# A change to a kernel

A Trainium2 kernel in raw Bass. Each change is traced through the code before it is run; then its result is given, and at the end why.

## The kernel

This version passes the check below. Parts that the changes do not touch are left out, as marked.

~~~python
from contextlib import ExitStack
import numpy as np
import concourse.bass as bass
from concourse import mybir
P = 128
F32 = mybir.dt.float32
BF16 = mybir.dt.bfloat16
ALU = mybir.AluOpType
ACT = mybir.ActivationFunctionType
AX = mybir.AxisListType
ds = bass.ds
BANK = 512
# ... lines 13 to 24 left out
def adaln_mamba_moe(nc, t, out, dbg=None):
    B, T, C = t["x"].shape
    KC = C // P
# ... lines 28 to 31 left out
    TAPS = t["conv_w"].shape[1]
    NT = T // P
    NTA = B * NT
    CH = T // BANK
    NE = t["smha_sim"].shape[1]
    HD = t["qkv"].shape[3]
    IM = t["w1"].shape[2]
    KI = IM // P
    QKV = 3 * HD
    SCALE = float(HD) ** -0.5
    TPC = BANK // P
# ... lines 43 to 45 left out
    with ExitStack() as whole:
        in_use = []
        def sem(name):
            in_use.append(nc.alloc_semaphore(name=name))
            return in_use[-1]
# ... lines 51 to 54 left out
        def sb(ctx, name, shape, dt=F32):
            return ctx.enter_context(nc.sbuf_tensor(name, shape, dt))
        def psum(ctx, name, shape, dt=F32):
            return ctx.enter_context(nc.psum_tensor(name, shape, dt))
# ... lines 59 to 64 left out
        ident = sb(whole, "ident", [P, P])
        a_neg = sb(whole, "a_neg", [P, ND, NS])
        simn = sb(whole, "simn", [P, 2, KC, NE])
# ... lines 68 to 70 left out
        st = sb(whole, "st", [P, NTA * 6])
        mean = sb(whole, "mean", [P, NTA])
        rstd = sb(whole, "rstd", [P, NTA])
        ssq = sb(whole, "ssq", [P, NTA])
        rnorm = sb(whole, "rnorm", [P, NTA])
        SA, CA, GA, SB, CB, GB = range(6)
        def tile(buf, i, width=C):
            return buf[:, ds(i * width, width)]
        def variance(then, std, diff, lo, hi):
            _, mean0, cv0, _, mean1, cv1 = (st[:].rearrange("p (t s) -> p s t", s=6)[:, v, lo:hi] for v in range(6))
            then(nc.vector.tensor_tensor(diff[:, lo:hi], mean0, mean1, ALU.subtract))
            then(nc.vector.tensor_tensor(mean[:, lo:hi], mean0, mean1, ALU.add))
            then(nc.vector.tensor_tensor(std[:, lo:hi], cv0, cv1, ALU.add))
            then(nc.vector.scalar_tensor_tensor(out=diff[:, lo:hi], in0=diff[:, lo:hi], scalar=0.25,
                                                in1=diff[:, lo:hi], op0=ALU.mult, op1=ALU.mult))
            then(nc.vector.tensor_scalar_mul(mean[:, lo:hi], mean[:, lo:hi], 0.5))
            then(nc.vector.tensor_scalar(std[:, lo:hi], std[:, lo:hi], 1.0 / C, EPS_LN, ALU.mult, ALU.add))
# ... lines 88 to 98 left out
            std = sb(ph, "std", [P, NTA])
            diff = sb(ph, "diff", [P, NTA])
# ... lines 101 to 188 left out
                def then(ins):
                    step[0] += 1
                    ins.then_inc(u_dve, 1)
                    dve.wait_ge(u_dve, step[0])
# ... lines 193 to 209 left out
        def gate_buffers(ctx, tag, n):
            shapes = {"lg": [P, n, NE], "l2": [P, n, NE], "mask": [P, n, NE], "one": [P, n, NE], "key": [P, n, NE],
                      "rank": [P, NE], "red": [P, 6, n]}
            return {name: sb(ctx, f"{tag}_{name}", shape) for name, shape in shapes.items()}
# ... lines 214 to 241 left out
        def gate_weights(then, which, lo, n, gb):
            l2, mask, red = gb["l2"], gb["mask"], gb["red"]
            out_w = rw[:, which, lo * NE:(lo + n) * NE].rearrange("p (t e) -> p t e", e=NE)
            then(nc.vector.tensor_tensor(l2[:], l2[:], mask[:], ALU.mult))
            then(nc.vector.tensor_reduce(red[:, 3, :], l2[:], AX.X, ALU.add))
            then(nc.vector.reciprocal(red[:, 4, :], red[:, 3, :]))
            then(nc.vector.tensor_tensor(out_w, l2[:], red[:, 4, :].unsqueeze(2).to_broadcast([P, n, NE]), ALU.mult))
        for b in range(B):
            lo = b * NT
            with ExitStack() as seq:
# ... lines 252 to 260 left out
                with ExitStack() as ph:
# ... lines 262 to 272 left out
                    NBR = 2 * TPC
# ... lines 274 to 315 left out
                    def _(pe):
# ... lines 317 to 369 left out
                        def turn_du(v):
# ... lines 371 to 376 left out
                            for j in range(TPC):
                                at = c * BANK + j * P
# ... lines 379 to 420 left out
                    def _(act):
                        def squares(c):
                            for p in range(TPC):
                                i = c * TPC + p
                                act.wait_ge(s_h, i + 1)
                                if i:
                                    act.wait_ge(s_sqn, i)
                                nc.scalar.activation(junk[:], h[c % HR][:, p * C:(p + 1) * C], ACT.Square,
                                                     accum_out=ssq[:, lo + i:lo + i + 1]).then_inc(s_sqn, 1)
# ... lines 430 to 440 left out
                        def keep_in(c):
                            for m in range(ND):
                                at = c * ND + m
# ... lines 444 to 541 left out
                    def _(dve):
                        step = [0]
                        def then(ins):
                            step[0] += 1
                            ins.then_inc(s_v, 1)
                            dve.wait_ge(s_v, step[0])
# ... lines 548 to 579 left out
                        def convolve(c):
                            for pair in range(0, ND, 2):
                                for k in range(TAPS):
                                    for j in range(2):
                                        m, at = pair + j, (c * ND + pair) * TAPS + 2 * k + j
# ... lines 585 to 649 left out
                with ExitStack() as ph:
# ... lines 651 to 666 left out
                    s_cb = [sem(f"z{b}_cb{r}") for r in range(2)]
# ... lines 668 to 778 left out
                    def _(dve):
# ... lines 780 to 782 left out
                        def step(c, n, q):
# ... lines 784 to 797 left out
                with ExitStack() as ph:
# ... lines 799 to 805 left out
                    if b == 0:
                        gsign = sb(ph, "gsign", [P, B, C])
                        gmag = sb(ph, "gmag", [P, B, C])
                        std = sb(ph, "std1", [P, NTA])
                        diff = sb(ph, "diff1", [P, NTA])
# ... lines 811 to 813 left out
                    s_wz, s_wo, s_z, s_zs, s_yt, s_yd, s_yg, s_o, s_x, s_cen, s_h, s_og, s_r, s_v, s_bn, s_var, s_std = (
# ... lines 815 to 828 left out
                    def _(pe):
                        def gate_and_turn(c):
                            for m in range(ND):
# ... lines 832 to 839 left out
                                at = c * ND + m
# ... lines 841 to 875 left out
                    def _(dve):
# ... lines 877 to 922 left out
                        step = [0]
                        def then(ins):
                            step[0] += 1
                            ins.then_inc(s_v, 1)
                            dve.wait_ge(s_v, step[0])
# ... lines 928 to 959 left out
                        if b == 0:
                            dve.wait_ge(s_std, 1)
                            then(nc.vector.reciprocal(rstd[:, NT:NTA], std[:, NT:NTA]))
            retire_semaphores()
        with ExitStack() as ffn:
# ... lines 965 to 984 stand in the diff
                    pst = [psum(pro, f"q_pst{p}", [P, 2, P]) for p in range(2)]
                    psn = psum(pro, "n1_psn", [P, BANK])
                    psl = psum(pro, "n1_psl", [P, BANK])
                    (s_wq, s_vec, s_bn, s_d, s_ve, s_sd, s_c, s_h, s_cn, s_nb, s_sq, s_tr, s_cp, s_lg, s_ga, s_gx,
                     s_rank, s_q, s_comb, s_t, s_a) = (sem("f_" + n) for n in (
                         "wq", "vec", "bn", "d", "ve", "sd", "c", "h", "cn", "nb", "sq", "tr", "cp", "lg", "ga", "gx",
# ... lines 991 to 1004 left out
                    def _(pool):
                        for e in range(NE):
                            nc.gpsimd.memset(gb["rank"][:, e:e + 1], float(NE - e)).then_inc(s_rank, 1)
                    @block.tensor
                    def _(pe):
                        def turn(i):
                            pe.wait_ge(s_nb, i + 1)
                            if 0 < i - GT or 2 <= i < GT:
                                pe.wait_ge(s_cp, i if i > GT else i - 1)
                            for k in range(KC):
                                last = nc.tensor.transpose(turned(i)[:, k * P:(k + 1) * P], nb[i % GT][:, k * P:(k + 1) * P],
                                                           ident[:])
                            last.then_inc(s_tr, 1)
# ... lines 1018 to 1024 stand in the diff
                            pe.wait_ge(s_comb, (i + 1) * NE)
                            if i >= 2:
                                pe.wait_ge(s_a, i - 1)
                            for s in range(2):
                                last = nc.tensor.transpose(pst[i % 2][:, s, :], acc[i % 2][:, s * HD:(s + 1) * HD],
# ... lines 1030 to 1033 left out
                        for i in range(GT):
                            logits(i)
                        pe.wait_ge(s_wq, 16 * 3 * KC)
                        for i in range(NTA):
                            g, j = divmod(i, GT)
                            for e in range(NE):
# ... lines 1040 to 1046 stand in the diff
                                    turn_qk(i - 1)
                                if g + 1 < NGR and j in (5, 6):
                                    ahead = (g + 1) * GT + (j - 5) * 4 + e // 2
                                    if e % 2 == 0:
                                        turn(ahead)
# ... lines 1052 to 1055 left out
                    def _(act):
                        roots = [0]
                        def root_of(lo):
                            roots[0] += 1
                            act.wait_ge(s_ve, roots[0])
                            nc.scalar.activation(std[:, lo:lo + GT], std[:, lo:lo + GT], ACT.Sqrt).then_inc(s_sd, 1)
                        def squares(i):
                            act.wait_ge(s_nb, i + 1)
                            if i:
                                act.wait_ge(s_sq, i)
                            nc.scalar.activation(junk[:], nb[i % GT][:], ACT.Square,
# ... lines 1067 to 1073 stand in the diff
                            act.wait_ge(s_sq, (g + 1) * GT)
                            nc.scalar.activation(gb["red"][:, 0, :], ssq[:, g * GT:(g + 1) * GT],
                                                 ACT.Sqrt).then_inc(s_ga, 1)
                        def gate_exp(g):
                            act.wait_ge(s_gx, g + 1)
                            nc.scalar.activation(gb["l2"][:], gb["l2"][:], ACT.Exp).then_inc(s_ga, 1)
                        def keep_qkv(i):
# ... lines 1081 to 1083 left out
                            nc.scalar.activation(tile(va, i, HD), acc[i % 2][:, 2 * HD:QKV], ACT.Copy).then_inc(s_a, 1)
# ... lines 1085 to 1115 left out
                    def _(dve):
                        step = [0]
                        def then(ins):
                            step[0] += 1
                            ins.then_inc(s_d, 1)
                            dve.wait_ge(s_d, step[0])
                        rows = [0, 0]
                        def stats(src, lo):
                            hi = lo + GT
                            for i in range(lo, hi):
                                rows[0] += 1
                                nc.vector.bn_stats(tile(st, i, 6), tile(src, i)).then_inc(s_bn, 1)
                            dve.wait_ge(s_bn, rows[0])
                            variance(then, std, diff, lo, hi)
                            nc.vector.tensor_tensor(std[:, lo:hi], std[:, lo:hi], diff[:, lo:hi],
                                                    ALU.add).then_inc(s_ve, 1)
# ... lines 1132 to 1146 left out
                        def layer_norm(lo, n):
                            for i in range(lo, lo + n):
                                if i >= GT:
                                    dve.wait_ge(s_tr, i - GT + 1)
                                    dve.wait_ge(s_sq, i - GT + 1)
                                nc.vector.scalar_tensor_tensor(out=nb[i % GT][:], in0=tile(hs, i),
                                                               scalar=mean[:, i:i + 1], in1=vec[:, 0, :],
                                                               op0=ALU.subtract, op1=ALU.mult).then_inc(s_cn, 1)
                            for i in range(lo, lo + n):
                                dve.wait_ge(s_cn, i + 1)
                                nc.vector.scalar_tensor_tensor(out=nb[i % GT][:], in0=nb[i % GT][:],
                                                               scalar=rstd[:, i:i + 1], in1=vec[:, 1, :],
                                                               op0=ALU.mult, op1=ALU.add).then_inc(s_nb, 1)
                        def gate_first(g):
                            dve.wait_ge(s_lg, (g + 1) * GT)
                            dve.wait_ge(s_ga, 2 * g + 1)
                            gate_mask(then, 0, g * GT, GT, gb, psl[:, g * GT * NE:(g + 1) * GT * NE]).then_inc(s_gx, 1)
                        def gate_second(g):
                            dve.wait_ge(s_ga, 2 * g + 2)
                            gate_weights(then, 0, g * GT, GT, gb)
# ... lines 1167 to 1193 left out
                        for i in range(NTA):
# ... lines 1195 to 1198 left out
                            if more:
# ... lines 1200 to 1206 left out
                                if j == 3:
                                    dve.wait_ge(s_h, ahead + GT)
# ... lines 1209 to 1212 left out
                                if j == 5:
                                    layer_norm(ahead + HALF, HALF)
                                if j == 7:
                                    gate_first(g + 1)
                            combine(i, NE // 2, NE)
# ... lines 1218 to 1226 stand in the diff
                    cmask_b = sb(ph, "cmask_b", [P, P], BF16)
                    ident_b = sb(ph, "ident_b", [P, P], BF16)
                    part_max = [sb(ph, f"part_max{p}", [P, CH]) for p in range(2)]
                    part_sum = [sb(ph, f"part_sum{p}", [P, CH]) for p in range(2)]
# ... lines 1231 to 1234 left out
                    PER = BANK // C
                    NP = NE // PER
                    pss = psum(ph, "pss", [P, CH * BANK])
# ... lines 1238 to 1243 stand in the diff
                    groups = [[(s, min(s + TPC, i % NT + 1)) for s in range(0, i % NT + 1, TPC)] for i in range(NTA)]
                    base = [sum(len(x) for x in groups[:i]) for i in range(NTA + 1)]
# ... lines 1246 to 1253 stand in the diff
                        pool.wait_ge(s_mask, 1)
                        nc.gpsimd.affine_select(out=cmask[:], in_=cmask[:], compare_op=ALU.is_ge, fill=NEG, base=0,
                                                pattern=[[-1, P]], channel_multiplier=1).then_inc(s_mask, 1)
# ... lines 1257 to 1262 stand in the diff
                            b, r = divmod(i, NT)
# ... lines 1264 to 1269 stand in the diff
                                                        start=True, stop=not diagonal)
                                if diagonal:
                                    last = nc.tensor.matmul(pss[:, r * P:(r + 1) * P], ident_b[:], cmask_b[:],
                                                            start=False, stop=True)
                                last.then_inc(s_s, 1)
                        def turn_weights(i, c):
                            s0, s1 = groups[i][c]
                            n = base[i] + c
                            pe.wait_ge(s_e, n + 1)
                            if n:
                                pe.wait_ge(s_c, n)
# ... lines 1281 to 1283 left out
                        def weighted_values(i):
                            b, r = divmod(i, NT)
                            pe.wait_ge(s_c, base[i + 1])
                            if i:
# ... lines 1288 to 1294 stand in the diff
                            pe.wait_ge(s_at, i + 1)
                            if i * NP + n >= 2:
                                pe.wait_ge(s_add, (i * NP + n - 1) * PER)
                            nc.tensor.matmul(psp[:, n % 2, :], aT[i % 2][:], wp[:, n * BANK:(n + 1) * BANK],
# ... lines 1299 to 1301 left out
                        for i in range(NTA + 2):
# ... lines 1303 to 1305 left out
                            for c in range(max(count, NP)):
                                if c < count:
                                    turn_weights(i - 1, c)
                                if i >= 2 and c < NP:
# ... lines 1310 to 1323 stand in the diff
                                act.wait_ge(s_m, (i - 1) * NP)
                            nc.scalar.activation(aT[i % 2][:], pso[:], ACT.Copy).then_inc(s_at, 1)
                        def exponents(i):
                            act.wait_ge(s_bias, i + 1)
                            if i >= 2:
                                act.wait_ge(s_tp, base[i - 1])
                                act.wait_ge(s_ri, 2 * (i - 1))
                            for c, (s0, s1) in enumerate(groups[i]):
                                nc.scalar.activation(pb[i % 2][:, s0 * P:s1 * P], pss[:, s0 * P:s1 * P], ACT.Exp,
                                                     bias=nbias[:, i % 2:i % 2 + 1], scale=SCALE,
                                                     accum_out=part_sum[i % 2][:, c:c + 1]).then_inc(s_e, 1)
                        for i in range(NTA + 2):
# ... lines 1336 to 1338 left out
                            if count:
                                keep_weights(i - 1, 0)
                            if i < NTA:
# ... lines 1342 to 1347 stand in the diff
                            p, n = i % 2, len(groups[i])
                            for c, (s0, s1) in enumerate(groups[i]):
                                dve.wait_ge(s_s, base[i] + c + 1)
                                nc.vector.reduce_max(part_max[p][:, c:c + 1], pss[:, s0 * P:s1 * P], AX.X).then_inc(s_d, 1)
                            dve.wait_ge(s_d, base[i] + i + n)
                            if i >= 2:
                                dve.wait_ge(s_e, base[i - 1])
                            nc.vector.reduce_max(top[:, p:p + 1], part_max[p][:, 0:n], AX.X).then_inc(s_d, 1)
                            dve.wait_ge(s_d, base[i] + i + n + 1)
# ... lines 1357 to 1364 left out
                        def scale_gates(i):
# ... lines 1366 to 1368 left out
                            nc.vector.tensor_scalar(rwn[i % 2][:], rw[:, 0, i * NE:(i + 1) * NE], rinv[:, i:i + 1], None,
                                                    ALU.mult).then_inc(s_rw, 1)
                        def combine(i, n):
                            dve.wait_ge(s_m, i * NP + n + 1)
                            dve.wait_ge(s_rw, i + 1)
                            for x in range(PER):
                                e = n * PER + x
                                if e:
                                    dve.wait_ge(s_add, i * NE + e)
                                nc.vector.scalar_tensor_tensor(
# ... lines 1379 to 1384 stand in the diff
                            if i >= 2:
                                for n in range(NP):
                                    combine(i - 2, n)
# ... lines 1388 to 1423 stand in the diff
                                     resid[:, c * (TPC * C):(c + 1) * (TPC * C)]
                                     .rearrange("p (t c) -> p t c", c=C)).then_inc(s_out, 16)
# ... lines 1426 to 1456 stand in the diff
                        pe.wait_ge(s_g, (c * NE + e + 1) * KI)
                        for i in range(TPC):
                            if i % TPB == 0 and c * NE + e >= 2:
# ... lines 1460 to 1471 stand in the diff
                            if c * NE + e + 1 < NCH * NE:
# ... lines 1473 to 1511 stand in the diff
                            if c * NE + e >= 2:
                                act.wait_ge(s_dn, (c * NE + e - 1) * TPC)
                            for m in range(KI):
                                at = (c * NE + e) * KI + m
                                act.wait_ge(s_up, at + 1)
# ... lines 1517 to 1570 stand in the diff
                            done = (c * NE + e) * TPC + i + 1
                            if i % TPB == 0:
                                dve.wait_ge(s_dn, done + (TPB - 1))
                            if e:
                                dve.wait_ge(s_cb, done - TPC)
# ... lines 1576 to 1606 stand in the diff
                        nc.gpsimd.tensor_tensor(resid[:, cols], resid[:, cols], hs[:, cols], ALU.add).then_inc(s_r, 1)
def kernel(**inputs):
    import concourse.bacc as _bacc
# ... lines 1610 to 1633 left out
~~~

## The check

Each version is built for the chip and then run in the instruction-level simulator with its race detector on. The run must end, and the outputs must be finite and agree with the reference within bounds. A version can fail by a data race, a semaphore race, a deadlock, NaN or inf, wrong values, a read of memory that it has not written, or a refusal by the build. The simulator fills memory that was never written with NaN and refuses most reads of bytes that still belong to an earlier tile.

## Change 1, to the kernel above

~~~diff
--- before.py
+++ after.py
@@ -965,20 +965,114 @@
             hs = sb(ffn, "hs", [P, NTA * C])
             rw = sb(ffn, "rw", [P, 2, NTA * NE])
             vec = sb(ffn, "vec", [P, 4, C])
+            GT = 8
+            EARLY = 4
+            NCH = B * CH
+            LOG = KC * P
+            nT = sb(ffn, "nT", [P, KC, NTA * P])
+            nb = [sb(ffn, f"f_nb{p}", [P, C]) for p in range(GT)]
+            junk = sb(ffn, "f_junk", [P, C])
+            std = sb(ffn, "f_std", [P, NTA])
+            diff = sb(ffn, "f_diff", [P, NTA])
+            n2 = gate_buffers(ffn, "n2", TPC)
+            shared = sb(ffn, "shared", [P, KC * NE * QKV])
+            wq = shared[:].rearrange("p (k e q) -> p k e q", k=KC, e=NE)
+            wp = shared[:, 0:NE * C]
+            EXPERT = KC * IM + KI * C
+            w1, w2 = [], []
+            for e in range(EARLY):
+                at = NE * C + e * EXPERT
+                w1.append(shared[:, at:at + KC * IM].rearrange("p (k i) -> p k i", k=KC))
+                w2.append(shared[:, at + KC * IM:at + EXPERT].rearrange("p (k c) -> p k c", k=KI))
+            (e_bn, e_d, e_ve, e_sd, e_cn, e_nb, e_sq, e_tr, e_cp, e_lg, e_ga, e_gx, e_rank, e_seen) = (
+                sem("e_" + n) for n in ("bn", "d", "ve", "sd", "cn", "nb", "sq", "tr", "cp", "lg", "ga", "gx",
+                                        "rank", "seen"))
+            e_w = [sem(f"e_w{e}") for e in range(NE)]
+            e_step = [0]
+            def load_expert(sp, e):
+                sp.dma_start(w1[e], t["w1"][e].rearrange("(k p) i -> p k i", p=P)).then_inc(e_w[e], 16)
+                sp.dma_start(w2[e], t["w2"][e].rearrange("(k p) c -> p k c", p=P)).then_inc(e_w[e], 16)
+            def e_then(dve, ins):
+                e_step[0] += 1
+                ins.then_inc(e_d, 1)
+                dve.wait_ge(e_d, e_step[0])
+            def e_stats(dve, c):
+                lo, hi = c * TPC, (c + 1) * TPC
+                for i in range(lo, hi):
+                    nc.vector.bn_stats(tile(st, i, 6), tile(hs, i)).then_inc(e_bn, 1)
+                dve.wait_ge(e_bn, hi)
+                variance(lambda ins: e_then(dve, ins), std, diff, lo, hi)
+                nc.vector.tensor_tensor(std[:, lo:hi], std[:, lo:hi], diff[:, lo:hi], ALU.add).then_inc(e_ve, 1)
+            def e_layer_norm(dve, c):
+                lo, hi = c * TPC, (c + 1) * TPC
+                dve.wait_ge(e_sd, c + 1)
+                e_then(dve, nc.vector.reciprocal(rstd[:, lo:hi], std[:, lo:hi]))
+                for i in range(lo, hi):
+                    if c:
+                        dve.wait_ge(e_tr, i - TPC + 1)
+                        dve.wait_ge(e_sq, i - TPC + 1)
+                    nc.vector.scalar_tensor_tensor(out=nb[i % TPC][:], in0=tile(hs, i), scalar=mean[:, i:i + 1],
+                                                   in1=vec[:, 2, :], op0=ALU.subtract,
+                                                   op1=ALU.mult).then_inc(e_cn, 1)
+                for i in range(lo, hi):
+                    dve.wait_ge(e_cn, i + 1)
+                    nc.vector.scalar_tensor_tensor(out=nb[i % TPC][:], in0=nb[i % TPC][:],
+                                                   scalar=rstd[:, i:i + 1], in1=vec[:, 3, :],
+                                                   op0=ALU.mult, op1=ALU.add).then_inc(e_nb, 1)
+            def e_gate_first(dve, c, bank):
+                dve.wait_ge(e_lg, (c + 1) * TPC)
+                dve.wait_ge(e_ga, 2 * c + 1)
+                gate_mask(lambda ins: e_then(dve, ins), 1, c * TPC, TPC, n2, bank[:, LOG:LOG + TPC * NE]).then_inc(e_gx, 1)
+            def e_gate_second(dve, c):
+                dve.wait_ge(e_ga, 2 * c + 2)
+                gate_weights(lambda ins: e_then(dve, ins), 1, c * TPC, TPC, n2)
+                dve.sem_inc(e_seen, 1)
+            def e_turn(pe, i, bank):
+                pe.wait_ge(e_nb, i + 1)
+                if i:
+                    pe.wait_ge(e_cp, i)
+                for k in range(KC):
+                    last = nc.tensor.transpose(bank[:, k * P:(k + 1) * P], nb[i % TPC][:, k * P:(k + 1) * P],
+                                               ident[:])
+                last.then_inc(e_tr, 1)
+            def e_logits(pe, i, bank):
+                pe.wait_ge(e_cp, i + 1)
+                if i >= TPC:
+                    pe.wait_ge(e_seen, i // TPC)
+                at = LOG + (i % TPC) * NE
+                for k in range(KC):
+                    last = nc.tensor.matmul(bank[:, at:at + NE], nT[:, k, i * P:(i + 1) * P],
+                                            simn[:, 1, k, :], start=(k == 0), stop=(k == KC - 1))
+                last.then_inc(e_lg, 1)
+            def e_root_of(act, c):
+                act.wait_ge(e_ve, c + 1)
+                nc.scalar.activation(std[:, c * TPC:(c + 1) * TPC], std[:, c * TPC:(c + 1) * TPC],
+                                     ACT.Sqrt).then_inc(e_sd, 1)
+            def e_squares(act, i):
+                act.wait_ge(e_nb, i + 1)
+                if i:
+                    act.wait_ge(e_sq, i)
+                nc.scalar.activation(junk[:], nb[i % TPC][:], ACT.Square,
+                                     accum_out=ssq[:, i:i + 1]).then_inc(e_sq, 1)
+            def e_keep_turned(act, i, bank):
+                act.wait_ge(e_tr, i + 1)
+                nc.scalar.activation(nT[:, :, i * P:(i + 1) * P],
+                                     bank[:, 0:KC * P].rearrange("p (k n) -> p k n", k=KC),
+                                     ACT.Copy).then_inc(e_cp, 1)
+            def e_gate_root(act, c):
+                act.wait_ge(e_sq, (c + 1) * TPC)
+                nc.scalar.activation(n2["red"][:, 0, :], ssq[:, c * TPC:(c + 1) * TPC],
+                                     ACT.Sqrt).then_inc(e_ga, 1)
+            def e_gate_exp(act, c):
+                act.wait_ge(e_gx, c + 1)
+                nc.scalar.activation(n2["l2"][:], n2["l2"][:], ACT.Exp).then_inc(e_ga, 1)
             with ExitStack() as att:
                 qT = sb(att, "qT", [P, NTA * P])
                 kT = sb(att, "kT", [P, NTA * P])
                 va = sb(att, "va", [P, NTA * HD])
                 with ExitStack() as pro:
-                    GT = 8
                     NGR = NTA // GT
                     RING = 4
-                    wq = sb(pro, "wq", [P, KC, NE, QKV])
-                    n1T = sb(pro, "n1T", [P, KC, NTA * P])
-                    nb = [sb(pro, f"f_nb{p}", [P, C]) for p in range(GT)]
-                    junk = sb(pro, "f_junk", [P, C])
-                    std = sb(pro, "f_std", [P, NTA])
-                    diff = sb(pro, "f_diff", [P, NTA])
                     acc = [sb(pro, f"q_acc{p}", [P, QKV]) for p in range(2)]
                     gb = gate_buffers(pro, "n1", GT)
                     psq = psum(pro, "psq", [P, RING, BANK])
@@ -1018,7 +1112,7 @@
                         def logits(i):
                             pe.wait_ge(s_cp, i + 1)
                             for k in range(KC):
-                                last = nc.tensor.matmul(psl[:, i * NE:(i + 1) * NE], n1T[:, k, i * P:(i + 1) * P],
+                                last = nc.tensor.matmul(psl[:, i * NE:(i + 1) * NE], nT[:, k, i * P:(i + 1) * P],
                                                         simn[:, 0, k, :], start=(k == 0), stop=(k == KC - 1))
                             last.then_inc(s_lg, 1)
                         def turn_qk(i):
@@ -1040,7 +1134,7 @@
                                 if i * NE + e >= RING:
                                     pe.wait_ge(s_comb, i * NE + e - RING + 1)
                                 for k in range(KC):
-                                    last = nc.tensor.matmul(psq[:, e % RING, 0:QKV], n1T[:, k, i * P:(i + 1) * P],
+                                    last = nc.tensor.matmul(psq[:, e % RING, 0:QKV], nT[:, k, i * P:(i + 1) * P],
                                                             wq[:, k, e, :], start=(k == 0), stop=(k == KC - 1))
                                 last.then_inc(s_q, 1)
                                 if e == NE // 2 - 1 and i:
@@ -1067,7 +1161,7 @@
                                                  accum_out=ssq[:, i:i + 1]).then_inc(s_sq, 1)
                         def keep_turned(i):
                             act.wait_ge(s_tr, i + 1)
-                            nc.scalar.activation(n1T[:, :, i * P:(i + 1) * P],
+                            nc.scalar.activation(nT[:, :, i * P:(i + 1) * P],
                                                  turned(i)[:, 0:KC * P].rearrange("p (k n) -> p k n", k=KC),
                                                  ACT.Copy).then_inc(s_cp, 1)
                         def gate_root(g):
@@ -1218,9 +1312,9 @@
                             if more and j == 7:
                                 gate_second(g + 1)
                 with ExitStack() as ph:
-                    wp = sb(ph, "wp", [P, NE * C])
-                    pb = [sb(ph, f"pb{p}", [P, T]) for p in range(2)]
-                    pT = [sb(ph, f"pT{p}", [P, NT, P]) for p in range(2)]
+                    pb = [nT[:, p, NTA * P - T:NTA * P] for p in range(2)]
+                    pT = [nT[:, g // 3, (g % 3 + 1) * BANK:(g % 3 + 2) * BANK].rearrange("p (j n) -> p j n", n=P)
+                          for g in range(CH)]
                     rwn = [sb(ph, f"rwn{p}", [P, NE]) for p in range(2)]
                     aT = [sb(ph, f"aT{p}", [P, P]) for p in range(2)]
                     cmask = sb(ph, "cmask", [P, P])
@@ -1238,6 +1332,8 @@
                     pst = psum(ph, "a_pst", [P, TPC, P])
                     pso = psum(ph, "a_pso", [P, P])
                     psp = psum(ph, "psp", [P, 2, BANK])
+                    spare = pss[:, (CH - 1) * BANK:CH * BANK]
+                    EMPTY = NT + 4
                     s_wp, s_mask, s_s, s_d, s_bias, s_e, s_tp, s_c, s_ri, s_pv, s_rw, s_at, s_m, s_add = (
                         sem("a_" + n) for n in ("wp", "mask", "s", "d", "bias", "e", "tp", "c", "ri", "pv", "rw", "at",
                                                 "m", "add"))
@@ -1246,8 +1342,12 @@
                     block = ph.enter_context(nc.Block())
                     @block.sync
                     def _(sp):
-                        sp.dma_start(wp[:].rearrange("p (e c) -> p e c", c=C),
+                        sp.dma_start(wp.rearrange("p (e c) -> p e c", c=C),
                                      t["o_proj"].rearrange("e h c -> h e c")).then_inc(s_wp, 16)
+                        for e in range(EARLY):
+                            load_expert(sp, e)
+                        for e in range(EARLY):
+                            sp.wait_ge(e_w[e], 32)
                     @block.gpsimd
                     def _(pool):
                         nc.gpsimd.memset(cmask[:], 0.0).then_inc(s_mask, 1)
@@ -1257,6 +1357,8 @@
                         pool.wait_ge(s_mask, 2)
                         nc.gpsimd.tensor_copy(cmask_b[:], cmask[:]).then_inc(s_mask, 1)
                         nc.gpsimd.tensor_copy(ident_b[:], ident[:]).then_inc(s_mask, 1)
+                        for e in range(NE):
+                            nc.gpsimd.memset(n2["rank"][:, e:e + 1], float(NE - e)).then_inc(e_rank, 1)
                     @block.tensor
                     def _(pe):
                         def scores(i):
@@ -1264,6 +1366,8 @@
                             for c, (s0, s1) in enumerate(groups[i]):
                                 if i and c < len(groups[i - 1]):
                                     pe.wait_ge(s_e, base[i - 1] + c + 1)
+                                elif i > NT and c == CH - 1:
+                                    pe.wait_ge(e_seen, 1)
                                 diagonal = s1 == r + 1
                                 last = nc.tensor.matmul(pss[:, s0 * P:s1 * P], qT[:, i * P:(i + 1) * P],
                                                         kT[:, b * T + s0 * P:b * T + s1 * P],
@@ -1288,7 +1392,7 @@
                                 pe.wait_ge(s_at, i)
                             for s in range(r + 1):
                                 last = nc.tensor.matmul(pso[:], va[:, (b * NT + s) * HD:(b * NT + s + 1) * HD],
-                                                        pT[i % 2][:, s, :],
+                                                        pT[s // TPC][:, s % TPC, :],
                                                         start=(s == 0), stop=(s == r))
                             last.then_inc(s_pv, 1)
                         def project(i, n):
@@ -1310,14 +1414,20 @@
                                     project(i - 2, c)
                             if count:
                                 weighted_values(i - 1)
+                            if i == EMPTY:
+                                pe.wait_ge(s_e, base[NT])
+                            if EMPTY < i <= EMPTY + TPC:
+                                e_logits(pe, i - EMPTY - 1, spare)
+                            if EMPTY <= i < EMPTY + TPC:
+                                e_turn(pe, i - EMPTY, spare)
                     @block.scalar
                     def _(act):
                         def keep_weights(i, c):
                             s0, s1 = groups[i][c]
-                            if i >= 2:
-                                act.wait_ge(s_pv, i - 1)
+                            if i:
+                                act.wait_ge(s_pv, i)
                             act.wait_ge(s_tp, base[i] + c + 1)
-                            nc.scalar.activation(pT[i % 2][:, s0:s1, :], pst[:, 0:s1 - s0, :], ACT.Copy).then_inc(s_c, 1)
+                            nc.scalar.activation(pT[c][:, 0:s1 - s0, :], pst[:, 0:s1 - s0, :], ACT.Copy).then_inc(s_c, 1)
                         def keep_output(i):
                             act.wait_ge(s_pv, i + 1)
                             if i >= 2:
@@ -1342,6 +1452,17 @@
                                 exponents(i)
                             for c in range(1, count):
                                 keep_weights(i - 1, c)
+                            if i == TPC + 6:
+                                e_root_of(act, 0)
+                            if i == TPC + 10:
+                                for p in range(TPC):
+                                    e_squares(act, p)
+                            if i == TPC + 11:
+                                e_gate_root(act, 0)
+                            if EMPTY <= i < EMPTY + TPC:
+                                e_keep_turned(act, i - EMPTY, spare)
+                            if i == EMPTY + TPC + 2:
+                                e_gate_exp(act, 0)
                     @block.vector
                     def _(dve):
                         def softmax_bias(i):
@@ -1379,6 +1500,7 @@
                                     out=tile(hs, i), in0=psp[:, n % 2, x * C:(x + 1) * C],
                                     scalar=rwn[i % 2][:, e:e + 1], in1=tile(hs, i),
                                     op0=ALU.mult, op1=ALU.add).then_inc(s_add, 1)
+                        dve.wait_ge(e_rank, NE)
                         for i in range(NTA + 2):
                             if i < NTA:
                                 softmax_bias(i)
@@ -1388,36 +1510,31 @@
                             if 1 <= i <= NTA:
                                 inverse_sum(i - 1)
                                 scale_gates(i - 1)
+                            if i == TPC + 4:
+                                dve.wait_ge(s_add, TPC * NE)
+                                e_stats(dve, 0)
+                            if i == TPC + 8:
+                                e_layer_norm(dve, 0)
+                            if i == EMPTY + TPC + 2:
+                                e_gate_first(dve, 0, spare)
+                            if i == EMPTY + TPC + 3:
+                                e_gate_second(dve, 0)
             with ExitStack() as ph:
-                NCH = B * CH
                 UNITS = 3
-                w1 = sb(ph, "w1", [P, KC, NE, IM])
-                w2 = sb(ph, "w2", [P, KI, NE, C])
-                n2T = sb(ph, "n2T", [P, KC, NTA * P])
-                nb = [sb(ph, f"e_nb{p}", [P, C]) for p in range(TPC)]
-                junk = sb(ph, "e_junk", [P, C])
-                std = sb(ph, "e_std", [P, NTA])
-                diff = sb(ph, "e_diff", [P, NTA])
-                gb = gate_buffers(ph, "n2", TPC)
+                for e in range(EARLY, NE):
+                    w1.append(sb(ph, f"w1_{e}", [P, KC, IM])[:])
+                    w2.append(sb(ph, f"w2_{e}", [P, KI, C])[:])
                 inter = [sb(ph, f"inter{p}", [P, KI, BANK]) for p in range(2)]
                 psg = [psum(ph, f"psg{x}", [P, BANK]) for x in range(UNITS)]
                 psx = psum(ph, "e_psx", [P, BANK])
                 psm = psum(ph, "psm", [P, 2, TPC, C])
-                LOG = KC * P
-                (s_w, s_bn, s_d, s_ve, s_sd, s_cn, s_nb, s_sq, s_tr, s_cp, s_lg, s_ga, s_gx, s_rank, s_seen,
-                 s_up, s_g, s_dn, s_cb, s_f, s_r, s_out) = (sem("e_" + n) for n in (
-                     "w", "bn", "d", "ve", "sd", "cn", "nb", "sq", "tr", "cp", "lg", "ga", "gx", "rank", "seen",
-                     "up", "g", "dn", "cb", "f", "r", "out"))
+                s_up, s_g, s_dn, s_cb, s_f, s_r, s_out = (sem("e_" + n) for n in ("up", "g", "dn", "cb", "f", "r", "out"))
                 block = ph.enter_context(nc.Block())
                 out_rows = out.rearrange("b (t p) c -> p (b t) c", p=P)
                 @block.sync
                 def _(sp):
-                    for k in range(KC):
-                        sp.dma_start(w1[:, k], t["w1"][:, k * P:(k + 1) * P, :]
-                                     .rearrange("e p i -> p e i")).then_inc(s_w, 16)
-                    for k in range(KI):
-                        sp.dma_start(w2[:, k], t["w2"][:, k * P:(k + 1) * P, :]
-                                     .rearrange("e p c -> p e c")).then_inc(s_w, 16)
+                    for e in range(EARLY, NE):
+                        load_expert(sp, e)
                     for c in range(NCH):
                         sp.wait_ge(s_r, c + 1)
                         sp.dma_start(out_rows[:, c * TPC:(c + 1) * TPC, :],
@@ -1426,31 +1543,16 @@
                     sp.wait_ge(s_out, 16 * NCH)
                 @block.tensor
                 def _(pe):
-                    def turn(i):
-                        pe.wait_ge(s_nb, i + 1)
-                        if i:
-                            pe.wait_ge(s_cp, i)
-                        for k in range(KC):
-                            last = nc.tensor.transpose(psx[:, k * P:(k + 1) * P], nb[i % TPC][:, k * P:(k + 1) * P],
-                                                       ident[:])
-                        last.then_inc(s_tr, 1)
-                    def logits(i):
-                        pe.wait_ge(s_cp, i + 1)
-                        if i >= TPC:
-                            pe.wait_ge(s_seen, i // TPC)
-                        at = LOG + (i % TPC) * NE
-                        for k in range(KC):
-                            last = nc.tensor.matmul(psx[:, at:at + NE], n2T[:, k, i * P:(i + 1) * P],
-                                                    simn[:, 1, k, :], start=(k == 0), stop=(k == KC - 1))
-                        last.then_inc(s_lg, 1)
                     def up(c, e):
+                        if c == 0:
+                            pe.wait_ge(e_w[e], 32)
                         for m in range(KI):
                             at = (c * NE + e) * KI + m
                             if at >= UNITS:
                                 pe.wait_ge(s_g, at - UNITS + 1)
                             for k in range(KC):
-                                last = nc.tensor.matmul(psg[at % UNITS][:], w1[:, k, e, m * P:(m + 1) * P],
-                                                        n2T[:, k, c * BANK:(c + 1) * BANK],
+                                last = nc.tensor.matmul(psg[at % UNITS][:], w1[e][:, k, m * P:(m + 1) * P],
+                                                        nT[:, k, c * BANK:(c + 1) * BANK],
                                                         start=(k == 0), stop=(k == KC - 1))
                             last.then_inc(s_up, 1)
                     def down(c, e):
@@ -1460,12 +1562,8 @@
                                 pe.wait_ge(s_cb, (c * NE + e - 2) * TPC + i + TPB)
                             for m in range(KI):
                                 last = nc.tensor.matmul(psm[:, e % 2, i, :], inter[e % 2][:, m, i * P:(i + 1) * P],
-                                                        w2[:, m, e, :], start=(m == 0), stop=(m == KI - 1))
+                                                        w2[e][:, m, :], start=(m == 0), stop=(m == KI - 1))
                             last.then_inc(s_dn, 1)
-                    for i in range(TPC):
-                        turn(i)
-                        logits(i)
-                    pe.wait_ge(s_w, 16 * (KC + KI))
                     up(0, 0)
                     for c in range(NCH):
                         for e in range(NE):
@@ -1473,39 +1571,11 @@
                                 up(c + (e + 1) // NE, (e + 1) % NE)
                             down(c, e)
                             if c + 1 < NCH and 3 <= e <= 6:
-                                logits((c + 1) * TPC + e - 3)
+                                e_logits(pe, (c + 1) * TPC + e - 3, psx)
                             if c + 1 < NCH and 2 <= e <= 5:
-                                turn((c + 1) * TPC + e - 2)
+                                e_turn(pe, (c + 1) * TPC + e - 2, psx)
                 @block.scalar
                 def _(act):
-                    def root_of(c):
-                        act.wait_ge(s_ve, c + 1)
-                        nc.scalar.activation(std[:, c * TPC:(c + 1) * TPC], std[:, c * TPC:(c + 1) * TPC],
-                                             ACT.Sqrt).then_inc(s_sd, 1)
-                    def squares(i):
-                        act.wait_ge(s_nb, i + 1)
-                        if i:
-                            act.wait_ge(s_sq, i)
-                        nc.scalar.activation(junk[:], nb[i % TPC][:], ACT.Square,
-                                             accum_out=ssq[:, i:i + 1]).then_inc(s_sq, 1)
-                    def keep_turned(i):
-                        act.wait_ge(s_tr, i + 1)
-                        nc.scalar.activation(n2T[:, :, i * P:(i + 1) * P],
-                                             psx[:, 0:KC * P].rearrange("p (k n) -> p k n", k=KC),
-                                             ACT.Copy).then_inc(s_cp, 1)
-                    def gate_root(c):
-                        act.wait_ge(s_sq, (c + 1) * TPC)
-                        nc.scalar.activation(gb["red"][:, 0, :], ssq[:, c * TPC:(c + 1) * TPC],
-                                             ACT.Sqrt).then_inc(s_ga, 1)
-                    def gate_exp(c):
-                        act.wait_ge(s_gx, c + 1)
-                        nc.scalar.activation(gb["l2"][:], gb["l2"][:], ACT.Exp).then_inc(s_ga, 1)
-                    root_of(0)
-                    for i in range(TPC):
-                        squares(i)
-                        keep_turned(i)
-                    gate_root(0)
-                    gate_exp(0)
                     for c in range(NCH):
                         more = c + 1 < NCH
                         for e in range(NE):
@@ -1517,54 +1587,18 @@
                                 nc.scalar.activation(inter[e % 2][:, m, :], psg[at % UNITS][:],
                                                      ACT.Gelu).then_inc(s_g, 1)
                             if more and e == 1:
-                                root_of(c + 1)
+                                e_root_of(act, c + 1)
                             if more and e == 2:
                                 for i in range(TPC):
-                                    squares((c + 1) * TPC + i)
+                                    e_squares(act, (c + 1) * TPC + i)
                             if more and 3 <= e <= 6:
-                                keep_turned((c + 1) * TPC + e - 3)
+                                e_keep_turned(act, (c + 1) * TPC + e - 3, psx)
                             if more and e == 3:
-                                gate_root(c + 1)
+                                e_gate_root(act, c + 1)
                             if more and e == 7:
-                                gate_exp(c + 1)
+                                e_gate_exp(act, c + 1)
                 @block.vector
                 def _(dve):
-                    step = [0]
-                    def then(ins):
-                        step[0] += 1
-                        ins.then_inc(s_d, 1)
-                        dve.wait_ge(s_d, step[0])
-                    def stats(c):
-                        lo, hi = c * TPC, (c + 1) * TPC
-                        for i in range(lo, hi):
-                            nc.vector.bn_stats(tile(st, i, 6), tile(hs, i)).then_inc(s_bn, 1)
-                        dve.wait_ge(s_bn, hi)
-                        variance(then, std, diff, lo, hi)
-                        nc.vector.tensor_tensor(std[:, lo:hi], std[:, lo:hi], diff[:, lo:hi], ALU.add).then_inc(s_ve, 1)
-                    def layer_norm(c):
-                        lo, hi = c * TPC, (c + 1) * TPC
-                        dve.wait_ge(s_sd, c + 1)
-                        then(nc.vector.reciprocal(rstd[:, lo:hi], std[:, lo:hi]))
-                        for i in range(lo, hi):
-                            if c:
-                                dve.wait_ge(s_tr, i - TPC + 1)
-                                dve.wait_ge(s_sq, i - TPC + 1)
-                            nc.vector.scalar_tensor_tensor(out=nb[i % TPC][:], in0=tile(hs, i), scalar=mean[:, i:i + 1],
-                                                           in1=vec[:, 2, :], op0=ALU.subtract,
-                                                           op1=ALU.mult).then_inc(s_cn, 1)
-                        for i in range(lo, hi):
-                            dve.wait_ge(s_cn, i + 1)
-                            nc.vector.scalar_tensor_tensor(out=nb[i % TPC][:], in0=nb[i % TPC][:],
-                                                           scalar=rstd[:, i:i + 1], in1=vec[:, 3, :],
-                                                           op0=ALU.mult, op1=ALU.add).then_inc(s_nb, 1)
-                    def gate_first(c):
-                        dve.wait_ge(s_lg, (c + 1) * TPC)
-                        dve.wait_ge(s_ga, 2 * c + 1)
-                        gate_mask(then, 1, c * TPC, TPC, gb, psx[:, LOG:LOG + TPC * NE]).then_inc(s_gx, 1)
-                    def gate_second(c):
-                        dve.wait_ge(s_ga, 2 * c + 2)
-                        gate_weights(then, 1, c * TPC, TPC, gb)
-                        dve.sem_inc(s_seen, 1)
                     def combine(c, e):
                         for i in range(TPC):
                             at = c * TPC + i
@@ -1576,31 +1610,24 @@
                             nc.vector.scalar_tensor_tensor(
                                 out=tile(hs, at), in0=psm[:, e % 2, i, :], scalar=rw[:, 1, at * NE + e:at * NE + e + 1],
                                 in1=tile(hs, at), op0=ALU.mult, op1=ALU.add).then_inc(s_cb, 1)
-                    dve.wait_ge(s_rank, NE)
-                    stats(0)
-                    layer_norm(0)
-                    gate_first(0)
-                    gate_second(0)
                     for c in range(NCH):
                         more = c + 1 < NCH
                         for e in range(NE):
                             combine(c, e)
                             if more and e == 0:
-                                stats(c + 1)
+                                e_stats(dve, c + 1)
                             if more and e == 1:
-                                layer_norm(c + 1)
+                                e_layer_norm(dve, c + 1)
                             if more and e == 6:
-                                gate_first(c + 1)
+                                e_gate_first(dve, c + 1, psx)
                         dve.wait_ge(s_cb, (c + 1) * NE * TPC)
                         span = hs[:, c * (TPC * C):(c + 1) * (TPC * C)].rearrange("p (t c) -> p t c", c=C)
                         nc.vector.tensor_tensor(span, span, mod[:, c // CH, GB, :].unsqueeze(1)
                                                 .to_broadcast([P, TPC, C]), ALU.mult).then_inc(s_f, 1)
                         if more:
-                            gate_second(c + 1)
+                            e_gate_second(dve, c + 1)
                 @block.gpsimd
                 def _(pool):
-                    for e in range(NE):
-                        nc.gpsimd.memset(gb["rank"][:, e:e + 1], float(NE - e)).then_inc(s_rank, 1)
                     for c in range(NCH):
                         pool.wait_ge(s_f, c + 1)
                         cols = slice(c * (TPC * C), (c + 1) * (TPC * C))
~~~

### Trace

1. The hunks in order.
 - Hunk 1: moves `nT`, `nb`, `junk`, `std`, `diff` and the gate buffers `n2` to `ffn` scope. Makes `shared` hold `wq`, later `wp` and four experts. Adds the `e_*` semaphores and helpers.
 - Hunks 2-4: `n1T` becomes `nT`.
 - Hunk 5: `pb` and `pT` become slices of `nT`; `pT` goes by chunk rather than by parity.
 - Hunk 6: `spare` is the last bank of `pss`; `EMPTY = NT + 4`.
 - Hunks 7-8: early expert loads on SP; rank memsets on the Pool engine.
 - Hunks 9-11: new wait in `scores`, new `pT` index, and `e_turn`/`e_logits` on the PE.
 - Hunks 11-14: `keep_weights` waits `s_pv >= i`; ACT and DVE run chunk 0 of the second norm and gate inside attention.
 - Rest of hunk 14 and the remaining hunks: the FFN loses its prologue, loads experts 4 to 7 and waits `e_w[e]`.

2. Shapes. `turn(ahead)` with `e // 2` and `combine(i, NE // 2, NE)` suggest NE = 8. PSUM holds `pss` (CH banks), `pst`, `pso` and two of `psp`, so CH <= 4. `g // 3` with three slots per row fits CH = 4, T = 2048, NT = 16, NTA = 32, B = 2, KC = 2, C = 256, HD = 128. IM is taken as 256, which makes EXPERT = 512 + 512 = 1024. `shared` is 2·8·384 = 6144 words; `wp` takes 0..2047 and four experts take 2048..6143, an exact fit. These values are inferred from the printed uses, since the input shapes are not printed.

3. Do the views in `nT` overlap? `pb[p]` is row p, columns 2048..4095. `pT[0..2]` is row 0, columns 512..2047; `pT[3]` is row 1, columns 512..1023. `e_keep_turned` for tiles 0..3 writes columns 0..511 of both rows. All are disjoint. The dtype stays F32, as `pb` and `pT` had by default. The first reads follow writes under the new names: `pb` by `exponents`, `pT` by `keep_weights`. The old `nT` readers are in the `pro` block, which ends before this one.

4. Reuse of `shared`: `wq` is read only in `pro`; `wp` and the experts are loaded in the next block. That needs the block end to order engines, on which the old `wp`, placed after `wq` was freed, would also have leaned; the `nc.Block()` exit is the only ordering printed. Each `e_w[e]` gets two DMAs of 16 and is only waited at 32, the full count, as the Trainium skill (DMA page) demands. SP waits all four before leaving.

5. `pT` is now single. `keep_weights(i, c)` overwrites `pT[c]`, last read by `weighted_values(i-1)`, whose `s_pv` increment brings the count to i. The wait is `act.wait_ge(s_pv, i)`, which is exact. For i = 0 there is no reader. Can it deadlock? In ACT trip i+1 it needs PE trip i's last step, `weighted_values(i-1)`, which needs `s_c >= base[i]`, produced in ACT trip i. No cycle. The read index `pT[s // TPC][:, s % TPC, :]` matches the write at `0:s1-s0` of chunk c, because s0 = 4c.

6. Chunk 0 statistics. DVE trip 8: `combine(6)` has been issued, `s_add >= 32` covers tiles 0..3 (8 each), and only DVE increments it. Nothing later in attention writes hs tiles 0..3. `e_stats` sends `e_bn` to 4, then `e_ve` to 1. Are dependent DVE operations waited for? `e_then` waits after each one, and `e_layer_norm` waits `e_cn` before reading `nb` back.

7. ACT trip 10 waits `e_ve >= 1` (DVE 8). DVE trip 12 waits `e_sd >= 1` (ACT 10). ACT trip 14 waits `e_nb` up to 4 (DVE 12). ACT trip 15 needs its own `e_sq` = 4. DVE 8 needs exponents of tile 7 at most, from ACT 7; DVE 12 needs those of tile 11, from ACT 11. Each wait points to an earlier trip, so no cycle appears here.

8. The bank `spare` is `pss` columns 1536..2047. In batch 0, tiles 12..15 use it. At PE trip 20, `pe.wait_ge(s_e, base[NT])` covers every exponent through tile 15; each exponent follows its bias and thus the DVE maximum, so both readers are done. Tiles 16..27 have r = 0..11 and reach chunk 2 at most, a different bank.

9. Trips 20..24 on PE: `e_turn(0)`; then `e_logits(0)`, `e_turn(1)`; up to `e_logits(3)` at 24. `e_turn(i)` waits `e_cp >= i` and `e_logits(i)` waits `e_cp >= i + 1`, so ACT's read of tile i ends before the PE writes that bank again. Could ACT read while `e_logits(i-1)` still writes? ACT waits `e_tr` from `e_turn(i)`, issued after those logits, and the Trainium skill (TensorE page) says matmuls complete in program order. Transposes take columns 0..255, logits 256..287. A `start=True` clears only written-bits, and every earlier logits group is complete, so the values stay.

10. Does ACT waiting inside trip 20 stall the PE? `e_keep_turned(0)` comes after `exponents(20)` and all of `keep_weights(19)`. PE trip 20 needs `keep_weights(19)`, plus `s_at` for tile 18 and `s_add` from DVE trip 20. Where ACT calls `keep_output` is left out; a call at the head of trip i for tile i-2 would fit its waits. Under that reading nothing PE 20 needs lies behind the new wait. Trips 21 to 23 repeat this.

11. Gate. DVE trip 26 waits `e_lg >= 4` (PE 24) and `e_ga >= 1` (ACT 15), reads the spare bank, then raises `e_gx`. ACT trip 26 ends with `e_gate_exp`. DVE 27 waits `e_ga >= 2`, then `sem_inc(e_seen)` after fully waited operations. DVE 26 needs `project(24)`, from PE 26, which needs no ACT 27 work. DVE 27 needs `project(25)`, whose ACT step lies past ACT 26. Acyclic.

12. Who guards the bank when tile 28 takes it back? `groups[27]` has 3 entries (r = 11), so for c = 3 the first branch fails and `elif i > NT and c == CH - 1` waits `e_seen >= 1`. For tiles 29..31 the ordinary `s_e` branch applies. PE 28 waits on DVE 27, which needs scores 27 and PE 27 only. Closed, with no cycle.

13. `n2["rank"]` is set on the Pool engine in SBUF and DVE waits `e_rank >= NE` first. `ssq`, `mean`, `rstd`, `std` and `diff` have no other attention user in the printed lines.

14. FFN. `up(0, e)` waits `e_w[e] >= 32`, which also covers `w2[e]` for `down`. The removed prologue left `e_cp`, `e_lg`, `e_ga`, `e_seen` at 4, 4, 2, 1, the values the next chunk expects: tile 4's logits wait `e_seen >= 1`, and `e_gate_first(1)` waits `e_ga >= 3`. `up(1, 0)` is issued at e = 7, after `e_logits(7)` waited `e_cp >= 8`. No retirement of semaphores stands between the blocks in the printed diff.

15. Space: `pro` grows only by the small `n2`. Attention replaces `wp`, `pb`, `pT` (8 + 16 + 16 KiB) with buffers that `pro` already carried. The FFN carries 12 KiB more in weights and `nb`, but the 48 KiB of q, k, v are gone by then. The full total cannot be formed.

16. Weighing: no fault was found. The riskiest access is the PE's use of the `spare` bank between tiles 15 and 28, closed by `s_e >= base[NT]` before and `e_seen >= 1` after. Next is the single `pT`, closed by `s_pv >= i`. The remaining doubt is in omitted ACT and DVE lines. The forecast is that the version passes.

Verdict before the run: it passes the check (chance of passing: 88 in 100).

### Result

The version passed the check. It also gave the right result on a Trainium2 chip.

## Why change 1 passed

A near version failed with a data race:

~~~text
PsumBankConflict: PSUM bank conflict (core 0): Activation READ(pss) and the earlier PE WRITE(pss) both use PSUM bank 3, partitions 0-31, and nothing orders them: the earlier instruction is PE instruction #18266 and engine Activation is only synchronized with PE instructions through #18264.
Prior Instruction I-25033 :  PE Matmult out=[dt.float32@pss_set+1792:[[2048, 128], [1, 8]]] in=[dt.float32@simn_set+24:[[32, 128], [1, 8]], dt.float32@nT_set+4096:[[8192, 128], [1, 128]]] start_tensor_calc=False stop_tensor_calc=True tile_size=(128, 128) tile_position=(0, 0)  update:S[e_lg]++1
[cut]
~~~

From that version to this one:

~~~diff
--- before.py
+++ after.py
@@ -1417,8 +1417,8 @@
                             if i == EMPTY:
                                 pe.wait_ge(s_e, base[NT])
+                            if EMPTY < i <= EMPTY + TPC:
+                                e_logits(pe, i - EMPTY - 1, spare)
                             if EMPTY <= i < EMPTY + TPC:
                                 e_turn(pe, i - EMPTY, spare)
-                            if EMPTY < i <= EMPTY + TPC:
-                                e_logits(pe, i - EMPTY - 1, spare)
                     @block.scalar
                     def _(act):
~~~

The shared bank is where it could most easily break. `spare` is the last bank of `pss`, and both `e_turn` and `e_logits` write it while the Activation engine reads it in `e_keep_turned`. That reader waits only for `e_tr`. In trip 21 the PE issues `e_logits(pe, i - EMPTY - 1, spare)` for tile 0 first, then `e_turn` for tile 1. The `e_tr` increment that releases the read of tile 1 therefore follows the logits, and the Trainium skill (TensorE page) has matmuls complete in program order. `pe.wait_ge(e_cp, i + 1)` keeps those logits behind the earlier read.

The near version issues the two calls the other way round. Its message names a PE write at `pss_set+1792`, which is 1536 + 256, the first logits column of bank 3, with `S[e_lg]`. The operand `nT_set+4096` is the second K block of tile 0. Activation was ordered only through #18264, while the write was #18266: likely the last transpose of tile 1, then two logits matmuls. The read is likely `e_keep_turned` of tile 1. The columns differ, but the PSUM page makes the hazard one of bank and quadrant.

The trace in hindsight. The forecast was right, and step 9 decided it, asking exactly the question the near version fails. The message confirms the shapes that step 2 inferred for KC, NE and NTA.

Step 7 is false at "DVE 12 needs those of tile 11, from ACT 11". `groups[11]` has three entries; `project(10, 2)` follows `turn_weights(11, 2)`, which waits for `keep_weights(11, 1)`, issued after `exponents(12)` in ACT trip 12. That is still before ACT 14, and the bias of tile 12 comes first in DVE 12, so no cycle arises.

Step 12 is false at "needs scores 27 and PE 27 only": `e_gate_second` also waits `e_ga >= 2`, from ACT 26.

Step 10 guessed where `keep_output` is called; step 15 left the total open. The pass shows that this build fits and does not deadlock; it does not show where `keep_output` is called.

To carry over. When two PE writers share one PSUM bank with a reader on another engine that waits for only one of them, check that the PE issues the awaited writer last, or keeps the other behind a wait for the read, even if the columns are disjoint.
